# A change to a kernel

A Trainium2 kernel in raw Bass. Each change is traced through the code before it is run; then its result is given, and at the end why.

## The inputs

From the reference program:

~~~python
kernel_name = 'mk_vit_tower_d1_tok_img512_r4_1c4fde'
~~~

The reference program's inputs, by name, type and shape:

~~~text
x: float32 [8, 512, 64, 2]
L0_tok_w1: float32 [64, 8]
L0_tok_w2: float32 [64, 8]
L0_tok_w3: float32 [64, 64]
L0_tok_w4: float32 [64, 8]
L0_tok_w5: float32 [64, 8]
L0_tok_w6: float32 [64, 64]
L0_tok_w7: float32 [64, 8]
L0_tok_w8: float32 [64, 8]
L0_tok_w9: float32 [64, 64]
L0_tok_w10: float32 [64, 8]
L0_tok_w11: float32 [64, 8]
L0_tok_w12: float32 [64, 64]
L0_tok_alpha: float32 [1]
L0_tok_gamma: float32 [1]
L0_attn_norm_g: float32 [128]
L0_attn_norm_b: float32 [128]
L0_attn_W_in: float32 [256, 128]
L0_attn_W_res: float32 [256, 256]
L0_attn_A: float32 [256]
L0_attn_W_B: float32 [256, 128]
L0_attn_w_delta: float32 [128]
L0_attn_b_delta: float32 []
L0_attn_ro_g: float32 [256]
L0_attn_ro_b: float32 [256]
L0_attn_W_ro: float32 [128, 256]
L0_attn_b_ro: float32 [128]
L0_attn_W_gate: float32 [128, 128]
L0_attn_b_gate: float32 [128]
L0_ffn_Wa: float32 [3, 160, 160]
L0_ffn_ba: float32 [3, 160]
L0_ffn_Ws: float32 [3, 160, 160]
L0_ffn_bs: float32 [3, 160]
~~~

## The kernel

This version passes the check below. Parts that the changes do not touch are left out, as marked.

~~~python
from contextlib import ExitStack
import numpy as np
import concourse.bass as bass
from concourse import mybir
F32 = mybir.dt.float32
F16 = mybir.dt.float16
BF16 = mybir.dt.bfloat16
I32 = mybir.dt.int32
ALU = mybir.AluOpType
ACT = mybir.ActivationFunctionType
AX_X = mybir.AxisListType.X
B, L, C = 8, 512, 64
D = C // 8
P = 128
NA = 4
NQ = L // P
NT = NQ * B
H = 256
NH = H // P
# ... lines 20 to 22 left out
AHEAD = 9
# ... lines 24 to 33 left out
REGIONS = 4
# ... lines 35 to 40 left out
def build(nc, x, w_wall, w_mats, w_rows, out):
    ctx = ExitStack()
    with ctx:
# ... lines 44 to 77 left out
        early = ys[:, :, :].rearrange("p n t -> p (n t)")
        x_t = early[:, 0:B * L].rearrange("p (b l) -> p b l", b=B)
        wall_sq = early[:, B * L:B * L + 512]
        rounded = early[:, B * L + 512:B * L + 1024].bitcast(F16).rearrange("p (i l) -> p i l", i=2)
        res_abs = early[:, B * L + 1024:B * L + 1536]
# ... lines 83 to 119 left out
        h_all = sb("h_all", [P, NT, P])
        gate_all = sb("gate_all", [P, NT, P])
        xn = sb("xn", [P, B, 1 + L])
        xd = sb("xd", [P, 2 * P * B])
        z_all = sb("z_all", [P, NT])
# ... lines 125 to 134 left out
        delta = sb("delta", [P, NT])
        sp_tmp = sb("sp_tmp", [P, 3, NT])
# ... lines 137 to 150 left out
        PS = ctx.enter_context(nc.psum_tensor("PS", [P, 8, 512], F32))
        PRE = [PS[:, i, :].rearrange("p (r m t b) -> p r m t b", r=REGIONS, m=NH, b=B) for i in range(2)]
        X = [PS[:, 2 + a, :] for a in range(NA)]
        TURNED16 = X[0].bitcast(F16)[:, 0:P]
        OUT = PS[:, 6, 0:NA * PV].rearrange("p (a w) -> p a w", a=NA)
        SPARE = PS[:, 6, NA * PV:512]
        MISC = PS[:, 7, :]
        SPREAD = MISC[:, 288:292]
        KEPT = MISC[:, 512 - P:512]
# ... lines 160 to 198 left out
        prob_ready = sem("prob_ready")
# ... lines 200 to 219 left out
        xd_ready = sem("xd_ready")
# ... lines 221 to 225 left out
        sigma_ready = sem("sigma_ready")
# ... lines 227 to 243 left out
        gate_scaled = sem("gate_scaled")
        r_diff_ready = sem("r_diff_ready")
        r_blend = sem("r_blend")
        r_base_ready = sem("r_base_ready")
        h2_ready = sem("h2_ready")
        ln_stat_a = sem("ln_stat_a")
        ln_stats = sem("ln_stats")
        ln_var_ready = sem("ln_var_ready")
        ln_pow_ready = sem("ln_pow_ready")
        ln_dev_ready = sem("ln_dev_ready")
        r_out = sem("r_out")
        out_done = sem("out_done")
        halves_moved = sem("halves_moved")
        sigma_third = sem("sigma_third")
        sigma_last = sem("sigma_last")
        sp_first = sem("sp_first")
        ssm_halved = sem("ssm_halved")
        sp_first_ready = sem("sp_first_ready")
        FREE, TWO_FREE, FOUR_FREE, EIGHT_FREE, ROWS_FREE = 1, 2, 4, 8, NH * B
        start_free = (r_dev_ready, ln_stats)
        start_two_free = (ln_dev_ready, readout_scaled, r_gelu, h2_ready)
        def tile_q(j):
            return j // B
        def tiles_at(work, p, newest):
            for lag in range(3):
                j = newest - lag
                if 0 <= j < NT:
                    work(p + STEPS * lag, j)
# ... lines 272 to 277 stand in the diff
        FIRST_READ = FIRST_DECAY + 1
        LAGS = 5
        IN_SCAN = (BODIES - FIRST_READ) * 4
        FULL = NT - B
        SPLIT = NT - B + B // 2
        HALF = P // 2
        THIRD = HALF // 2
        FED_EARLY = STEPS - 4
        assert IN_SCAN == SPLIT
        def h_of(j):
            return h_all[:, j, :] if j < FULL else h_last[:, j - FULL, :]
        def gate_of(j):
            return gate_all[:, j, :] if j < FULL else gate_last[:, j - FULL, :]
        sums_last = [one[:, FULL:NT, :] for one in (h_all, gate_all)]
        def last_quarter(j):
            pair, late = (j - FULL) % (B // 2), (j - FULL) // (B // 2)
            return pair * 2 * P + late * P
        def fed_for(j):
            return (j // 4 if j < FULL else 2 * (NQ - 1) + (j - FULL) // 2 if j < SPLIT else 2 * NQ - 1) * 8 + 8
        def body_readouts(readout, t, i):
            n = (i - FIRST_READ) * 4 + t // 4
            active = range(LAGS) if not isinstance(i, int) else range(min(LAGS, n + 1))
            readout(t % 4, n, (t // 4) % 2, active)
        def rest_of_readouts(readout):
            for n in range(IN_SCAN, NT + LAGS - 1):
                for u in range(4):
                    readout(u, n, n % 2, range(max(0, n - NT + 1), LAGS), alone=True)
        def read_banks(n, e):
# ... lines 306 to 312 left out
        def _(sp):
# ... lines 314 to 317 left out
            sp.wait_ge(h_ready, NT)
            for half in range(2):
                for side in range(2):
                    rows_to, rows_from = (slice(n * HALF, n * HALF + HALF) for n in (side, half))
                    sp.dma_start(h_last[rows_to, half * B // 2:half * B // 2 + B // 2, :],
                                 h_all[rows_from, FULL + side:NT:2, :]).then_inc(halves_moved, 16)
            sp.wait_ge(gate_scaled, NT)
            for half in range(2):
                for side in range(2):
                    rows_to, rows_from = (slice(n * HALF, n * HALF + HALF) for n in (side, half))
                    sp.dma_start(gate_last[rows_to, half * B // 2:half * B // 2 + B // 2, :],
                                 gate_all[rows_from, FULL + side:NT:2, :]).then_inc(halves_moved, 16)
# ... lines 330 to 332 left out
            for j in range(FULL, NT):
# ... lines 334 to 339 left out
            sp.wait_ge(out_done, 16 * (NT + B))
        @block.gpsimd
        def _(pool):
# ... lines 343 to 349 left out
            pool.sem_inc(sigma_ready, ROWS_FREE)
# ... lines 351 to 360 left out
            g.memset(half_col[:, :], 0.5)
            g.memset(exp_up[:, :], SHIFT * float(D) ** -0.5)
            g.memset(minus_one[:, :], -1.0)
            g.memset(xn[:, :, 0:1], 0.0)
            g.memset(keep_row[:, :], KEEP)
            g.memset(r_eps[:, 0:1], H * EPS / LEAK ** 2)
            g.memset(r_eps[:, 1:2], H * EPS)
            g.memset(ro_pair[:, :, P:P + 1], -1.0 / H)
            g.memset(values[:, :, :, C:PV], 1.0).then_inc(const_ready, 1)
            def root(first, last, n):
                pool.wait_ge(sc_step, n)
                g.tensor_tensor(s_two[:, first:last], s_col[:, first:last], minus_half[:, :].to_broadcast([P, last - first]), ALU.pow
                                ).then_inc(sc_root, 1)
            def low_part(j, a):
                pool.wait_ge(prob_ready, j * NA + a + 1)
                if j > 0:
                    pool.wait_ge(pv_done, (j - 1) * NA + a + 1)
                g.tensor_tensor(prob_lo[:, a, :], prob[:, a, :], prob_hi[:, a, :], ALU.subtract).then_inc(prob_lo_ready, 1)
            def norm_root(j):
                pool.wait_ge(stat_ready, j + 1)
                small_j = small[:, j % 2, :]
                g.tensor_tensor(small_j[:, 2:4], small_j[:, 0:2], minus_half[:, :].to_broadcast([P, 2]), ALU.pow).then_inc(norm_ready, 1)
            def gate_scale(j):
                pool.wait_ge(norm_ready, j + 1)
                if j > 1:
                    pool.wait_ge(gate_raw, j - 1)
                small_j = small[:, j % 2, :]
                g.tensor_scalar(small_j[:, 4:5], small_j[:, 0:1], small_j[:, 2:3], small_j[:, 3:4], ALU.mult, ALU.mult
# ... lines 389 to 398 stand in the diff
                pool.wait_ge(mix_made, 1)
                pool.wait_ge(scaled, 2)
                for b in range(B):
                    last = g.tensor_scalar(mix_s[:, b, :], mix[:, :], inv_s[:, b:b + 1], None, ALU.mult)
                last.then_inc(mix_ready, 1)
            root(0, 1, 1)
            pool.wait_ge(rows_loaded, 16)
            g.memset(mix[:, 1:2], 1.0)
            g.memset(mix[:, 3:4], 1.0)
            g.tensor_copy(mix[:, 0:1], alpha_col)
            g.tensor_copy(mix[:, 2:3], gamma_col).then_inc(mix_made, 1)
            root(1, B, 2)
            mixes()
            for j in range(AHEAD - 1):
                for a in range(NA):
                    low_part(j, a)
                norm_root(j)
                gate_scale(j)
            for i in range(FIRST_DECAY):
                for p in range(STEPS):
                    tiles_at(work, p, i + AHEAD)
            def readout(u, n, e, active, alone=False):
                def blend_ends(j):
                    now = h_of(j)
                    if j == FULL:
                        pool.wait_ge(halves_moved, 16 * 8)
                    pool.wait_ge(r_diff_ready, j + 1)
                    g.tensor_tensor(r_diff, r_diff, gate_of(j), ALU.mult
# ... lines 427 to 463 left out
            pool.wait_ge(h_ready, NT)
            pool.wait_ge(gate_scaled, NT)
# ... lines 466 to 473 left out
        def _(act):
# ... lines 475 to 495 left out
                                  ).then_inc(rounded_ready, 1)
            def weights_of(j, a):
                if a == 0:
                    act.wait_ge(turned_ready, j + 1)
                if j > 0:
                    act.wait_ge(prob_lo_ready, (j - 1) * NA + a + 1)
                a_.activation(prob[:, a, :], X[a], ACT.Exp, scale=e_col[:, j % B:j % B + 1], bias=exp_up[:, :])
            def high_part(j, a):
                if j > 0:
                    act.wait_ge(pv_done, (j - 1) * NA + a + 1)
                a_.activation(prob_hi[:, a, :], X[a], ACT.Exp, scale=e_col[:, j % B:j % B + 1], bias=exp_up[:, :]).then_inc(prob_ready, 1)
            def heads(j):
                act.wait_ge(coef_ready, j + 1)
                for k in range(2):
                    last = a_.activation(o_mul[:, k, :], OUT[:, 2 * k, 0:C], ACT.Copy, scale=coef[:, 2 * k:2 * k + 1])
                last.then_inc(o_ready, 1)
            def gate_tanh(j):
                act.wait_ge(gate_raw, j + 1)
                a_.activation(gate_all[:, j, :], gate_pre[:, :], ACT.Tanh, scale=0.5).then_inc(gate_ready, 1)
            def gate_half(j):
                act.wait_ge(gate_ready, j + 1)
                a_.activation(gate_all[:, j, :], gate_all[:, j, :], ACT.Identity, scale=0.5, bias=half_col[:, :]).then_inc(gate_scaled, 1)
            def work(p, j):
                a = of_a(p, 8, 2)
                if a is not None:
                    weights_of(j, a)
                a = of_a(p, 9, 2)
                if a is not None:
# ... lines 524 to 532 stand in the diff
                pre = PRE[t % 2][:, r, :, t // 2, :]
                a_.activation(y16[:, :].rearrange("p (m b) -> p m b", m=NH), pre, ACT.Tanh, scale=back).then_inc(y16_ready, 1)
                a_.activation(ys[:, :, bass.ds(i * STEPS + (1 + t), 1)].rearrange("p (m b) o -> p m (b o)", m=NH), pre,
                              ACT.Tanh, scale=back).then_inc(acted, 1)
                a_.activation(kp[:, :].rearrange("p (m b) -> p m b", m=NH), pre, ACT.Copy, scale=keep_scale
                              ).then_inc(kp_ready, 1)
            for b in range(5):
                square(b)
            evacuate(0, 0)
            evacuate(0, 1)
            for b in range(5, B):
                square(b)
            evacuate(0, 2)
            evacuate(0, 3)
            for j in range(AHEAD - 1):
                weights_of(j, 0)
                weights_of(j, 1)
                high_part(j, 0)
                if j == 0:
                    evacuate(1, 0)
                high_part(j, 1)
                if j == 0:
                    evacuate(1, 1)
                weights_of(j, 2)
                if j + 1 < B:
                    evacuate(j + 1, 2)
                high_part(j, 2)
                weights_of(j, 3)
# ... lines 561 to 569 left out
            for p in range(8, STEPS):
                work(p, AHEAD - 1)
                if p == 13:
                    gate_tanh(AHEAD - 2)
# ... lines 574 to 578 left out
            for i in range(FIRST_DECAY):
                for t in range(STEPS):
                    scan(t, i, i % REGIONS)
                    if t == 5 and i < AHEAD - 1:
# ... lines 583 to 586 left out
                    tiles_at(work, t, i + AHEAD)
# ... lines 588 to 626 left out
            a_.activation(sp_tmp[:, 0, FULL:NT], sp_tmp[:, 0, FULL:NT], ACT.Exp, scale=-1.0).then_inc(sp_ready, 1)
            act.wait_ge(pv_done, NA * NT)
            for t in range(STEPS):
                scan(t, FIRST_DECAY, FIRST_DECAY % REGIONS)
# ... lines 631 to 633 left out
            for i in range(FIRST_READ, BODIES):
                for t in range(STEPS):
                    scan(t, i, i % REGIONS)
# ... lines 637 to 643 left out
        def _(dve):
# ... lines 645 to 660 left out
            def wall_norms():
# ... lines 662 to 668 left out
                seq(v.reduce_max(col_max[:, :], X[0], AX_X))
# ... lines 670 to 681 left out
                    v.tensor_scalar(pick_s[:, k, at], s_col[:, at], pat[:, k:k + 1], None, ALU.mult)
                seq(v.tensor_tensor(s_two[:, at], s_col[:, at], s_col[:, at], ALU.mult))
                v.scalar_tensor_tensor(e_col[:, at], inv_s[:, at], float(D) ** -0.5, inv_s[:, at], ALU.mult, ALU.mult
                                       ).then_inc(scaled, 1)
            def stack(b, k):
                n_ = b * 4 + k
                dve.wait_ge(rounded_ready, n_ + 1)
                if k < 2:
                    out_, exact = (q_stack, k_stack)[k][:, b, :], pick_s[:, k, b:b + 1]
                    v.scalar_tensor_tensor(out_, PS[:, n_ % 2, :], exact, rounded[:, k, :], ALU.mult, ALU.subtract).then_inc(stacked, 1)
                else:
                    vals = values[:, b * NQ + 2 * (k - 2):b * NQ + 2 * (k - 2) + 2, :, :].rearrange("p n a w -> p (n a) w")
                    v.scalar_tensor_tensor(vals[:, :, PV:VW], PS[:, n_ % 2, :].rearrange("p (a c) -> p a c", c=C), s_col[:, b:b + 1],
                                           vals[:, :, 0:C], ALU.mult, ALU.subtract).then_inc(stacked, 1)
            def in_magnitudes():
                seq(v.tensor_scalar(ro_tmp[:, :], in_raw, -1.0, None, ALU.mult))
                seq(v.tensor_tensor(ro_tmp[:, :], ro_tmp[:, :], in_raw, ALU.max))
            def row_bounds():
                v.tensor_tensor(gate_t[:, P:P + 1], cols[:, 0:1], cols[:, 2:3], ALU.mult)
                v.reduce_max(setup[:, 17:18], ro_tmp[:, :], AX_X)
                seq(v.tensor_scalar(setup[:, 20:22], cols[:, 0:2], -1.0, None, ALU.mult))
                seq(v.tensor_tensor(setup[:, 20:22], setup[:, 20:22], cols[:, 0:2], ALU.max))
                v.scalar_tensor_tensor(setup[:, 18:19], setup[:, 20:21], NORM_MAX, setup[:, 21:22], ALU.mult, ALU.add
                                       ).then_inc(bounds_ready, 1)
                v.tensor_tensor(setup[:, 11:12], cols[:, 1:2], cols[:, 2:3], ALU.mult).then_inc(cvec_ready, 1)
            def all_bounds():
                dve.wait_ge(bounds_turned, 1)
# ... lines 709 to 722 stand in the diff
                for m in range(NH):
                    last = v.tensor_scalar(ro_s[:, m, :], ro_raw[:, m, :], ro_g_cols[:, m:m + 1], float(H) ** 0.5, ALU.mult, ALU.mult)
                last.then_inc(ro_scaled, 1)
            def first_states():
                v.memset(y16[:, :], 0.0).then_inc(y16_ready, 1)
                v.memset(y_lo[:, :], 0.0).then_inc(lo_ready, 1)
                v.memset(kp[:, :], 0.0).then_inc(kp_ready, 1)
                v.memset(kp_lo[:, :], 0.0).then_inc(kp_lo_ready, 1)
            def place_keep():
                dve.wait_ge(const_ready, 3)
                v.tensor_copy(KEPT, keep_row[:, :]).then_inc(keep_placed, 1)
            def take_bounds():
                dve.wait_ge(bounds_spread, 1)
                dve.wait_ge(rows_loaded, 16)
                v.tensor_tensor(setup[:, 12:13], SPREAD[:, 3:4], b_delta_col, ALU.add)
                v.tensor_copy(setup[:, 19:22], SPREAD[:, 0:3]).then_inc(bounds_taken, 1)
            def reach_of_sum():
                dve.wait_ge(bounds_taken, 1)
                seq(v.tensor_tensor(setup[:, 22:23], setup[:, 20:21], setup[:, 21:22], ALU.mult))
                seq(v.scalar_tensor_tensor(setup[:, 22:23], setup[:, 22:23], P / H, setup[:, 19:20], ALU.mult, ALU.add))
                seq(v.tensor_scalar(setup[:, 22:23], setup[:, 22:23], 2.0 ** -100, None, ALU.max))
            def powers_of_two():
                seq(v.scalar_tensor_tensor(setup[:, 4:5], setup[:, 22:23], 2.0 ** -12, setup[:, 19:20], ALU.mult, ALU.max))
                for one in (setup[:, 4:5], setup[:, 22:23]):
                    seq(v.tensor_scalar(one.bitcast(I32), one.bitcast(I32), 0x7F800000, None, ALU.bitwise_and))
            def inverse_powers():
                v.reciprocal(setup[:, 5:6], setup[:, 4:5])
# ... lines 750 to 777 left out
            def top_of(j, a):
                dve.wait_ge(scored, j * NA + a + 1)
                v.reduce_max(top[:, a:a + 1], X[a], AX_X).then_inc(top_ready, 1)
# ... lines 781 to 802 left out
            def low_part(j, a):
                dve.wait_ge(prob_ready, j * NA + a + 1)
# ... lines 805 to 836 left out
                b, q = j % B, j // B
                v.tensor_scalar(xn[:, b, 1 + q * P:1 + q * P + P], MISC[:, 0:P], cols[:, 0:1], cols[:, 1:2], ALU.mult, ALU.add).then_inc(xn_ready, 1)
            def difference(j):
                b, q = j % B, j // B
                now, last = (xn[:, b, 1 + q * P - back:1 + q * P - back + P] for back in range(2))
                dst = xd[:, :].rearrange("p (q t b) -> p q t b", q=2, b=B)
                dve.wait_ge(xn_ready, j + 1)
                v.scalar_tensor_tensor(dst[:, q % 2, :, b], last, -KEEP, now, ALU.mult, ALU.add).then_inc(xd_ready, 1)
            def gate_in(j):
                dve.wait_ge(gated, j + 1)
                dve.wait_ge(gscale_ready, j + 1)
                if j > 0:
                    dve.wait_ge(gate_ready, j)
                v.tensor_copy(z_all[:, j:j + 1], MISC[:, P:P + 1])
                v.scalar_tensor_tensor(gate_pre[:, :], MISC[:, 0:P], small[:, j % 2, 4:5], b_gate_row, ALU.mult, ALU.add
                                       ).then_inc(gate_raw, 1)
            def work(p, j):
                a = of_a(p, 1, 1)
                if a is not None:
                    top_of(j, a)
                if p == 5:
                    shift(j)
                    shift_rest(j)
                if p == 21:
                    sums_inverse(j)
                    coefficients(j)
                if p == 6:
                    queries(j)
# ... lines 865 to 881 stand in the diff
                dve.wait_ge(acted, n)
                v.tensor_tensor(y_lo[:, :], ys[:, :, bass.ds(i * STEPS + (1 + t), 1)].rearrange("p n o -> p (n o)"), y16[:, :],
                                ALU.subtract).then_inc(lo_ready, 1)
                dve.wait_ge(kp_ready, n + 1)
                if i < FIRST_DECAY:
                    v.tensor_tensor(kp_lo[:, :].rearrange("p (m b) -> p m b", m=NH), kp[:, :].rearrange("p (m b) -> p m b", m=NH), kp_hi,
                                    ALU.subtract).then_inc(kp_lo_ready, 1)
                else:
                    v.scalar_tensor_tensor(kp_lo[:, :].rearrange("p (m b) -> p m b", m=NH), PRE[t % 2][:, r, :, t // 2, :], setup[:, 24:25],
                                           kp_hi, ALU.mult, ALU.subtract
                                           ).then_inc(kp_lo_ready, 1)
            def softplus_step(k, cols, step, exp_ready):
                z, small_exp, ratio, square, series = z_all[:, cols], sp_tmp[:, 0, cols], sp_tmp[:, 0, cols], sp_tmp[:, 1, cols], sp_tmp[:, 2, cols]
                if k == 4:
                    dve.wait_ge(exp_ready, 1)
                elif k > 0:
                    dve.wait_ge(step, 1 if k == 2 else 2 if k == 3 else k)
                if k == 0:
                    one = v.tensor_scalar(z, z, setup[:, 12:13], None, ALU.add)
                elif k == 1:
                    one = v.tensor_scalar(square, z, -1.0, None, ALU.mult)
                elif k == 2:
                    one = v.tensor_scalar(delta[:, cols], z, 0.0, None, ALU.max)
                elif k == 3:
                    one = v.tensor_tensor(small_exp, z, square, ALU.max)
                elif k == 4:
                    one = v.tensor_scalar(square, small_exp, 2.0, None, ALU.add)
                elif k == 5:
                    one = v.reciprocal(square, square)
                elif k == 6:
                    one = v.tensor_tensor(ratio, small_exp, square, ALU.mult)
                elif k == 7:
                    one = v.tensor_tensor(square, ratio, ratio, ALU.mult)
                elif k == 8:
                    one = v.tensor_scalar(series, square, 1.0 / 15, None, ALU.mult)
                elif k < 15:
                    one = v.scalar_tensor_tensor(series, series, 1.0 / (2 * (15 - k) + 1), square, ALU.add, ALU.mult)
                elif k == 15:
                    one = v.scalar_tensor_tensor(series, series, 1.0, ratio, ALU.add, ALU.mult)
                else:
                    one = v.scalar_tensor_tensor(delta[:, cols], series, 2.0, delta[:, cols], ALU.mult, ALU.add)
                one.then_inc(step, 1)
            def softplus_first(t, i):
                def steps(first, last):
                    for k in range(first, last):
                        softplus_step(k, slice(0, FULL), sp_first, sp_first_ready)
                if (t, i) == (5, 16):
# ... lines 929 to 935 stand in the diff
                    for k in range(first, last):
                        softplus_step(k, slice(FULL, NT), sp_step, sp_ready)
                if (t, i) == (14, FIRST_DECAY - 1):
                    dve.wait_ge(gate_raw, NT)
                    steps(0, 4)
                if (t, i) == (15, FIRST_DECAY - 1):
                    steps(4, 7)
                if i == FIRST_DECAY and t < 3:
                    steps(7 + 3 * t, 10 + 3 * t)
                if (t, i) == (3, FIRST_DECAY):
                    steps(16, 17)
            def sigma_row(m, j, at, size, done, keep=keep_row):
                col = tile_q(j) * P + at
                row = ys[:, bass.ds(m * B + j % B, 1), bass.ds(col + 1, size)].rearrange("p o n -> p (o n)")
                v.tensor_tensor_scan(row, keep[:, 0:size], row, ys[:, bass.ds(m * B + j % B, 1), bass.ds(col, 1)]
                                     .rearrange("p o n -> p (o n)"), ALU.mult, ALU.add).then_inc(done, 1)
            def sigma(t, i):
                def rows_of(j, m, keep):
# ... lines 954 to 961 stand in the diff
                if FIRST_READ <= i < FIRST_READ + 5 and t in late:
                    n = 1 + 3 * (i - FIRST_READ) + late.index(t)
                    rows_of(STEPS + n // NH, n % NH, keep_row)
                if i == BODIES - 4 and t == 7:
                    dve.wait_ge(halves_moved, 16 * 8)
                if i in (BODIES - 4, BODIES - 3) and t in (7, 14):
                    half(2 * (i - BODIES + 4) + (t - 7) // 7)
                if i == BODIES - 2 and t % 4 > 1:
                    half(4 + t // 4 * 2 + t % 4 - 2)
                if i == BODIES - 1 and t in (2, 3, 6, 7):
                    half(12 + (2, 3, 6, 7).index(t))
                if i == BODIES - 1 and t in (0, 1, 4, 5):
                    third((0, 1, 4, 5).index(t))
                if i == BODIES - 1 and t >= 8:
                    third(4 + t - 8)
                    if t >= 12:
                        third(t)
            def last_sums(n, at, size, done):
                m, b = n % NH, n // NH
                dst = sums_last[m].rearrange("p (h k) (s n) -> p h k s n", h=2, s=2)[:, :, b // 2, b % 2, :]
                raw = ys[:, m * B + b, L - P:1 + L]
                first = raw[:, 0:1] if at == 0 else dst[:, (at - 1) // HALF, (at - 1) % HALF:(at - 1) % HALF + 1]
                v.tensor_tensor_scan(dst[:, at // HALF, at % HALF:at % HALF + size], keep_row[:, 0:size], raw[:, 1 + at:1 + at + size], first,
                                     ALU.mult, ALU.add).then_inc(done, 1)
            def half(n):
                dve.wait_ge(sigma_ready, (FULL - B + n // NH) * NH + NH + ROWS_FREE)
                last_sums(n, 0, HALF, sigma_half)
# ... lines 989 to 1014 left out
            for j in range(AHEAD - 1):
# ... lines 1016 to 1060 left out
            hat(AHEAD - 2)
            hat_copy(AHEAD - 2)
            normed(AHEAD - 2)
            difference(AHEAD - 2)
            readout_weights()
            gate_in(AHEAD - 2)
            for a in range(NA - 1):
                low_part(AHEAD - 1, a)
            for i in range(FIRST_DECAY):
                for t in range(STEPS):
                    scan(t, i, i % REGIONS)
                    sigma(t, i)
                    input_rows(t, i)
                    tiles_at(work, t, i + AHEAD)
# ... lines 1075 to 1087 left out
            def feed(s, c):
                if s > 0:
                    recur(s - 1, c)
                elif not (isinstance(c, int) and c == 0):
# ... lines 1092 to 1114 left out
            def blend(j, e):
# ... lines 1116 to 1121 left out
                dve.wait_ge(gate_scaled, NT)
# ... lines 1123 to 1150 left out
            dve.wait_ge(pv_done, NA * NT)
            v.memset(ssm[:, :, 0, :].rearrange("p m (b n) -> p m b n", b=B)[:, :, :, P - 1:P], 0.0).then_inc(ssm_zeroed, 1)
            dve.wait_ge(ssm_zeroed, 1)
            for t in range(STEPS):
                scan(t, FIRST_DECAY, FIRST_DECAY % REGIONS)
                sigma(t, FIRST_DECAY)
                softplus(t, FIRST_DECAY)
# ... lines 1158 to 1160 left out
            for i in range(FIRST_READ, BODIES):
                for t in range(STEPS):
                    scan(t, i, i % REGIONS)
# ... lines 1164 to 1172 left out
                    elif t % 2 == 1 and f < 8 * 2 * NQ:
# ... lines 1174 to 1177 left out
        def _(pe):
# ... lines 1179 to 1214 left out
            def score(j, a):
# ... lines 1216 to 1218 left out
                if j > 0:
                    pe.wait_ge(prob_ready, (j - 1) * NA + a + 1)
                t_.matmul(X[a], q_stack[rows(a), b, q * P:q * P + P], k_stack[rows(a), b, :], start=True, stop=True
# ... lines 1222 to 1225 left out
            def turn_scores(j):
                b = j % B
                pe.wait_ge(q_ready, j + 1)
                for k in range(NQ):
                    for a in range(NA):
                        last = t_.matmul(X[a][:, k * P:k * P + P], k_stack[rows(a), b, k * P:k * P + P], q_tile[rows(a), :],
                                         start=k == 0, stop=k == NQ - 1, skip_group_check=True)
                last.then_inc(turned_ready, 1)
            def weigh_high(j, a):
                b = j % B
                pe.wait_ge(prob_ready, j * NA + a + 1)
                if j > 0 and a == 0:
                    pe.wait_ge(h_ready, j)
                if j < B:
                    pe.wait_ge(stacked, b * 4 + 4)
                for k in range(NQ):
                    lhs, vals = prob_hi[:, a, k * P:k * P + P], values[:, b * NQ + k, a, :]
                    t_.matmul(OUT[:, a, :], lhs, vals[:, 0:PV], start=a == 0 and k == 0, stop=False, skip_group_check=True)
                    t_.matmul(OUT[:, a, 0:C], lhs, vals[:, PV:VW], start=False, stop=False, skip_group_check=True)
            def weigh_low(j, a):
                b = j % B
                pe.wait_ge(prob_lo_ready, j * NA + a + 1)
                for k in range(NQ):
                    last = t_.matmul(OUT[:, a, :], prob_lo[:, a, k * P:k * P + P], values[:, b * NQ + k, a, 0:PV], start=False,
                                     stop=a == NA - 1 and k == NQ - 1, skip_group_check=True)
                last.then_inc(pv_done, 1)
            def turn_hat(j):
# ... lines 1253 to 1259 stand in the diff
            def gate(j):
                pe.wait_ge(hat_copied, j + 1)
                pe.wait_ge(xn_ready, j + 1)
                t_.matmul(MISC[:, 0:P + 1], x_hat_t[:, :], gate_t, start=True, stop=True).then_inc(gated, 1)
            def work(p, j):
                if p == 1:
                    for a in range(NA):
                        score(j, a)
                if p == 6:
                    turn_shift(j)
# ... lines 1270 to 1283 stand in the diff
                dst = PRE[t % 2][:, r, :, t // 2, :]
                def spread_out(wts, st):
                    for k in range(NH):
                        for m in range(NH):
                            t_.matmul(dst[:, m, :], wts[:, k, m * P:m * P + P], st[:, k * B:k * B + B], start=False, stop=False,
                                      skip_group_check=True)
                pe.wait_ge(y16_ready, n)
                spread_out(res_hi, y16)
                spread_out(res_lo, y16)
                pe.wait_ge(kp_ready, n)
                t_.matmul(dst, carry_id_top[:, :], kp_hi, start=False, stop=False,
                          skip_group_check=True)
                pe.wait_ge(lo_ready, n)
                spread_out(res_hi, y_lo)
                pe.wait_ge(kp_lo_ready, n)
                t_.matmul(dst, carry_id[:, :], kp_lo[:, :].rearrange("p (m b) -> p m b", m=NH), start=False, stop=True,
                          skip_group_check=True).then_inc(pre_ready, 1)
            def fill(m, par, i, r, regions=2):
                src = xd[:, :].rearrange("p (i t two b) -> p i two t b", i=2 * B, two=2, b=B)
                first = i % (2 * B)
                t_.matmul(PRE[par][:, r:r + regions, m, :, :], in_t[:, m * P:m * P + P], src[:, first:first + regions, par, :, :],
                          start=r == 0 and m == 0, stop=True, skip_group_check=True)
            def fills(t, i, r):
                if r == REGIONS - 1 and t == 15 and i < BODIES - 1:
                    fill(0, 0, i + 1, 0, 1)
                    fill(1, 0, i + 1, 0, 1)
                elif r < 2 and t in (4, 5, 8, 9):
                    fill((t - 4) // 4, (t - 1) % 2, i + 1, r + 1, 1 + r)
            def scan_body(t, i, r):
                scan(t, i, r)
                if r == 0 and t == 0:
                    fill(0, 1, i, 0, 1)
                    fill(1, 1, i, 0, 1)
                fills(t, i, r)
            def turn_bounds():
                pe.wait_ge(bounds_ready, 1)
                t_.matmul(X[1][0:3, 0:P], setup[:, 16:19], ident[:, :], start=True, stop=True).then_inc(bounds_turned, 1)
            def spread_bounds():
                pe.wait_ge(amax_ready, 1)
                pe.wait_ge(cvec_ready, 1)
                t_.matmul(SPREAD[:, 0:3], ones[0:3, :], bound_diag[0:3, :], start=True, stop=True, skip_group_check=True)
                t_.matmul(SPREAD[:, 3:4], ones[:, :], setup[:, 11:12], start=False, stop=True, skip_group_check=True
                          ).then_inc(bounds_spread, 1)
            def pad(at, size):
                t_.matmul(at[:, 0:size], ident16[:, :], ballast[:, 0:size], start=False, stop=True, skip_group_check=True)
            def pads(t, i):
# ... lines 1330 to 1344 stand in the diff
                            pad(X[1], 500)
                elif t in (8, 9, 10):
                    if early:
# ... lines 1348 to 1356 stand in the diff
                    pad(X[0], 430)
            pe.wait_ge(const_ready, 2)
            pe.wait_ge(ballast_ready, 1)
            for n in range(7):
                keep_clock(X[2])
            pe.wait_ge(walls_squared, 1)
            t_.matmul(X[0], ones[:, :], wall_sq, start=True, stop=True).then_inc(walls_summed, 1)
            sum_energy(0, 1, 0)
            project(0, 0)
            project(0, 1)
            for n in range(4):
                keep_clock(X[2])
            turn_bounds()
            for n in range(4):
                keep_clock(X[2])
            score(0, 0)
            spread_bounds()
            for a in range(1, NA):
                score(0, a)
            project(0, 2)
            pe.wait_ge(keep_placed, 1)
            sum_energy(1, B, 1)
            project(0, 3)
            pe.wait_ge(const_ready, 3)
            turn_shift(0)
            for j in range(AHEAD - 1):
                turn_scores(j)
                if j == 0:
# ... lines 1385 to 1392 left out
                if j == AHEAD - 2:
# ... lines 1394 to 1418 left out
                weigh_high(j, 3)
                if j + 2 < B:
                    project(j + 2, 1)
                else:
                    clock_bank(1, 4)
                weigh_low(j, 3)
                turn_shift(j + 1)
                if j > 0:
                    pe.wait_ge(gate_raw, j)
                    for n in range(2):
                        keep_clock(MISC, 256)
            turn_scores(AHEAD - 1)
            for n in range(4):
                keep_clock(PS[:, 1, :])
            turn_hat(AHEAD - 2)
            for n in range(3):
                keep_clock(PS[:, 1, :])
            weigh_high(AHEAD - 1, 0)
            gate(AHEAD - 2)
            for n in range(4):
                keep_clock(PS[:, 1, :])
            weigh_high(AHEAD - 1, 1)
            for n in range(4):
                keep_clock(PS[:, 1, :])
            weigh_high(AHEAD - 1, 2)
            pe.wait_ge(wt_ready, 2)
            pe.wait_ge(xd_ready, B)
            fill(0, 0, 0, 0, 1)
# ... lines 1447 to 1454 stand in the diff
            def feed(s, c):
                m, k = s // 4, s % 4
                pe.wait_ge(ssm_done, c * 8 + (s - 1) + EIGHT_FREE)
                t_.matmul(PS[:, 6 + s % 2, 0:P], b_t[:, m * P:m * P + P],
                          xn[:, (c % 2) * 4 + k, 1 + half_q(c) * P:1 + half_q(c) * P + P],
                          start=True, stop=True).then_inc(ssm_fed, 1)
            def spread_delta(n):
                c = n // 4
                if c >= 4:
                    pe.wait_ge(decayed, 2 * (c - 4) + 2)
                dst = PS[:, 2 + c % 4, (n % 4) * P:(n % 4) * P + P]
                if n >= FULL:
                    dst = PS[:, 2 + c % 4, :].rearrange("p (k h s n) -> p k h s n", h=2, s=2, n=HALF)[:, n % 4 // 2, :, n % 2, :]
                t_.matmul(dst, delta[:, n:n + 1].to_broadcast([P, P]), ident[:, :],
                          start=True, stop=True).then_inc(spread, 1)
            def read_one(r, m, j, e):
                bank = PS[:, read_banks(j, e) + r, :]
                if j < FULL:
                    src = ys[:, m * B + j % B, 1 + (j // B) * P:1 + (j // B) * P + P] if r == 0 else ssm[:, m, j // B + 1, (j % B) * P:(j % B) * P + P]
                else:
                    at = last_quarter(j)
                    src = sums_last[m][:, j - FULL, :] if r == 0 else ssm[:, m, NQ, at:at + P]
                if m == 0:
                    t_.transpose(bank[:, 0:P], src, ident[:, :])
                one = t_.matmul(bank[:, NH * P:NH * P + P + 1], src, ro_pair[:, m, :], start=m == 0, stop=m == NH - 1, skip_group_check=True)
                if m == 1:
                    one = t_.transpose(bank[:, P:2 * P], src, ident[:, :])
                one.then_inc(read_piece, 1)
            def readout(u, n, e, active, alone=False):
                if 1 in active and u == 0:
                    read_one(1, 1, n - 1, 1 - e)
                if 0 in active and u == 1:
                    if n < FULL:
                        pe.wait_ge(sigma_ready, NH * n + NH + ROWS_FREE)
                    elif n < SPLIT:
# ... lines 1490 to 1492 left out
                    if alone and n == IN_SCAN:
                        pe.wait_ge(ssm_done, NT * NH + EIGHT_FREE)
                    elif alone and n == IN_SCAN + 1:
# ... lines 1496 to 1508 left out
            pe.wait_ge(pv_done, NA * NT)
# ... lines 1510 to 1512 left out
            for t in range(STEPS):
                scan_body(t, FIRST_DECAY, FIRST_DECAY % REGIONS)
# ... lines 1515 to 1520 left out
            for i in range(FIRST_READ, BODIES):
                for t in range(STEPS):
                    scan_body(t, i, i % REGIONS)
# ... lines 1524 to 1567 left out
~~~

## The check

Each version is built for the chip and then run in the instruction-level simulator with its race detector on. The run must end, and the outputs must be finite and agree with the reference within bounds. A version can fail by a data race, a semaphore race, a deadlock, NaN or inf, wrong values, a read of memory that it has not written, or a refusal by the build. The simulator fills memory that was never written with NaN and refuses most reads of bytes that still belong to an earlier tile. The race detector takes semaphore waits and drains, with what follows from them, as order. Queue order serves between TensorE's matmuls and transposes, except in the row-tile case below; on another engine it does not order a compute instruction's write after an earlier compute instruction's read, whatever the distance. It also counts as data races, when nothing orders them, two engines on one PSUM bank and 32-partition quadrant, reads included; two matmuls from different row tiles of one tiling mode into one bank and quadrant; and two Pool instructions in which different Q7 cores both read or both write the same 16 partitions, the cores being counted from each operand's start partition. A wait on an engine's compute instruction covers its earlier compute instructions. Most reads of SBUF or PSUM bytes last written under another tensor's name are refused, padding included.

## Change 1, to the kernel above

~~~diff
--- before.py
+++ after.py
@@ -272,6 +272,10 @@
         def of_a(p, first, step):
             a = (p - first) // step
             return a if 0 <= a < NA and p == first + a * step else None
+        def hat_slot(p, j):
+            return p if j < NT - 1 else p - 1
+        def over_border(j):
+            return j >= AHEAD and (j - AHEAD) % REGIONS == REGIONS - 1
         def half_q(c):
             return c // 2
         FIRST_DECAY = NT - AHEAD + 1
@@ -389,10 +393,10 @@
                                 ).then_inc(gscale_ready, 1)
             def work(p, j):
                 i = j + p // STEPS - AHEAD
-                if p == 24:
+                if p == hat_slot(25, j):
                     pool.wait_ge(lo_ready, i * STEPS + p % STEPS + 2)
                     norm_root(j)
-                if p == 27:
+                if p == hat_slot(28, j):
                     pool.wait_ge(lo_ready, i * STEPS + p % STEPS + 2)
                     gate_scale(j)
             def mixes():
@@ -524,9 +528,9 @@
                     high_part(j, a)
                 if p == 22:
                     heads(j)
-                if p == (30 if j == NT - 1 else 32) and j >= AHEAD - 1:
+                if p == (30 if j == NT - 1 else 33) and j >= AHEAD - 1:
                     gate_tanh(j)
-                if p == (31 if j == NT - 1 else 35) and j >= AHEAD - 1:
+                if p == (31 if j == NT - 1 else 36) and j >= AHEAD - 1:
                     gate_half(j)
             def scan(t, i, r):
                 act.wait_ge(pre_ready, i * STEPS + (t + 1))
@@ -709,14 +713,14 @@
                 seq(v.reduce_max(bound_max[0:3, :], X[1][0:3, 0:P], AX_X))
                 v.tensor_scalar(bound_diag[0:3, :], ident[0:3, 0:3], bound_max[0:3, :], None, ALU.mult).then_inc(amax_ready, 1)
             def input_rows(t, i):
-                if (t, i) == (8, 0):
+                if (t, i) == (9, 0):
                     v.tensor_scalar(inv_a[:, :], a_row, 1e-8, None, ALU.add).then_inc(inv_a_step, 1)
                 for n in range(4):
-                    if (t, i) == ((15, 0), (8, 1), (15, 1), (8, 2))[n]:
+                    if (t, i) == ((6, 1), (9, 1), (6, 2), (9, 2))[n]:
                         dve.wait_ge(inv_a_step, 1)
                         quarter = inv_a[:, n * C:n * C + C]
                         v.reciprocal(quarter, quarter).then_inc(inv_a_step, 1)
-                if (t, i) == (15, 2):
+                if (t, i) == (6, 3):
                     dve.wait_ge(inv_a_step, 5)
                     v.scalar_tensor_tensor(b_t[:, :], b_raw, -1.0, inv_a[:, :], ALU.mult, ALU.mult).then_inc(b_t_ready, 1)
             def readout_gains():
@@ -865,17 +869,18 @@
                 a = of_a(p, 10, 2)
                 if a is not None:
                     low_part(j, a)
-                if p == 22:
+                if p == hat_slot(23, j):
                     head_sums(j)
-                if p == 23:
+                if p == hat_slot(24, j):
                     moments(j)
-                if p == 25:
+                if p == (27 if j < NT - 1 else 25):
                     hat(j)
-                if p == 27:
+                if p == (29 if j < NT - 1 else 27):
                     hat_copy(j)
                     normed(j)
-                if p == 29:
+                if p == (31 if j % B < B - 1 else 29):
                     difference(j)
+                if p == (31 if j < NT - 1 else 29):
                     gate_in(j)
             def scan(t, i, r):
                 n = i * STEPS + (t + 1)
@@ -929,7 +934,7 @@
                     dve.wait_ge(gate_raw, FULL)
                 if t == 5 and 16 <= i < 22:
                     steps(3 * (i - 16), 3 * (i - 16) + 1)
-                if t == 9 and 16 <= i < 22:
+                if t == 11 and 16 <= i < 22:
                     steps(3 * (i - 16) + 1, min(17, 3 * (i - 16) + 3))
             def softplus(t, i):
                 def steps(first, last):
@@ -954,8 +959,8 @@
                     if m == 0:
                         dve.wait_ge(sigma_ready, (j - B) * NH + NH + ROWS_FREE)
                     sigma_row(m, j, 0, P, sigma_ready, keep)
-                if B <= i < FIRST_DECAY and t in (8, 15):
-                    rows_of(i - B, (8, 15).index(t), KEPT)
+                if B <= i < FIRST_DECAY and t in (6, 9):
+                    rows_of(i - B, (6, 9).index(t), KEPT)
                 late = (2, 6, 10)
                 if i == FIRST_DECAY and t == 1:
                     rows_of(STEPS, 0, keep_row)
@@ -1253,7 +1258,7 @@
                 pe.wait_ge(hat_ready, j + 1)
                 pe.wait_ge(keep_placed, 1)
                 if j >= AHEAD + B - 1:
-                    pe.wait_ge(sigma_ready, (j - AHEAD - B + 1) * NH + 1 + ROWS_FREE)
+                    pe.wait_ge(sigma_ready, (j - AHEAD - B + 1) * NH + NH + ROWS_FREE)
                 if j > 0:
                     pe.wait_ge(gate_raw, j)
                 t_.transpose(MISC[:, 0:P], x_hat[:, :], ident[:, :]).then_inc(hat_turned, 1)
@@ -1270,14 +1275,14 @@
                 if p == 7:
                     turn_scores(j)
                 for a in range(NA):
-                    if p == (12, 14, 15, 18)[a]:
+                    if p == ((11, 13, 18, 18) if over_border(j) else (11, 13, 15, 18))[a]:
                         weigh_high(j, a)
                 for a in range(NA):
-                    if p == (16, 16, 19, 19)[a]:
+                    if p == ((17, 19, 19, 20) if over_border(j) else (16, 16, 19, 19))[a]:
                         weigh_low(j, a)
-                if p == 27:
+                if p == hat_slot(28, j):
                     turn_hat(j)
-                if p == 29:
+                if p == hat_slot(30, j):
                     gate(j)
             def scan(t, i, r):
                 n = i * STEPS + (t + 1)
@@ -1330,15 +1335,11 @@
                 j = i + AHEAD
                 tile, early, fill_at = j < NT, j <= NT, i % REGIONS < 2 and t in (4, 5, 8, 9)
                 if t in (0, 2, 3):
-                    if early and (t > 0 or i % REGIONS > 0):
+                    if early and (t == 3 or i % REGIONS > 0):
                         pad(SPARE, 240)
                         pad(SPARE, 220)
-                elif t == 1:
-                    if early:
-                        pe.wait_ge(prob_ready, j * NA)
-                        pad(X[0], 360)
                 elif t in (4, 5, 6, 7):
-                    if tile:
+                    if tile and (t > 4 or i % REGIONS > 0):
                         pe.wait_ge(top_ready, j * NA + 2)
                         pad(X[1], 440)
                         if t == 6 or t < 6 and not fill_at:
@@ -1348,9 +1349,12 @@
                         pe.wait_ge(h_ready, j)
                         for n in range(2 if fill_at else 4):
                             pad(SPARE, 245)
-                elif tile and (t < 15 or i % REGIONS < REGIONS - 1):
+                elif tile and t > 10 and (t < 15 or i % REGIONS < REGIONS - 1):
                     pe.wait_ge(prob_ready, j * NA + 1)
                     pad(X[0], 440)
+                if t == 1 and early and not tile:
+                    pe.wait_ge(prob_ready, j * NA)
+                    pad(X[0], 360)
                 if early and not tile and (4 <= t <= 7 or t >= 11):
                     pe.wait_ge(prob_ready, NT * NA)
                     pad(X[0], 430)
@@ -1447,8 +1451,8 @@
             fill(1, 0, 0, 0, 1)
             for i in range(FIRST_DECAY):
                 for t in range(STEPS):
-                    if t == 15 and i % REGIONS == REGIONS - 1:
-                        pe.wait_ge(xd_ready, min(i + AHEAD, NT))
+                    if t == 15 and i % B == B - 1:
+                        pe.wait_ge(xd_ready, i + 1 + B)
                     scan_body(t, i, i % REGIONS)
                     pads(t, i)
                     tiles_at(work, t, i + AHEAD)
~~~

### Trace

1. The diff in order, facts only.
- Helpers `hat_slot` (slot p, or p-1 for tile 31) and `over_border` (j = 12, 16, 20, 24, 28).
- Pool: `norm_root` 24 to 25 and `gate_scale` 27 to 28; tile 31 stays at 24 and 27. Touches `small`.
- ACT: `gate_tanh` 32 to 33 and `gate_half` 35 to 36; tile 31 stays at 30 and 31.
- DVE `input_rows`: `inv_a`, `b_t` steps move to t = 9 and 6.
- DVE `work`: head_sums 23, moments 24, hat 27, hat_copy/normed 29, difference 31 or 29, gate_in 31; tile 31 keeps its old slots.
- `softplus_first`: t 9 to 11.
- `sigma`: t (8,15) to (6,9), reading KEPT in bank 7.
- `turn_hat`: its sigma_ready wait rises by one.
- PE `work`: weigh_high, weigh_low, turn_hat and gate slots, on banks 6 and 7.
- `pads`: several pads and their waits removed, on SPARE, X[0], X[1].
- PE main loop: `xd_ready` is waited for only at i = 7, 15, 23.

2. Slot arithmetic. `tiles_at` runs tile j at slot p in body i = j - 9 + p//16, step t = p%16. FIRST_DECAY = 32 - 9 + 1 = 24, so i is 0..23. Tile 31 has bodies 22 and 23 only, so any slot of 32 or more would be lost. Its slots are 22, 23, 24, 25, 27, 29, 30 and 31, so none is lost. Tile 30 reaches body 23 at slots 33 and 36 (t = 1, 4). Tile 8 enters the loop at slot 16; `over_border(8)` is false, so its head 3 stays at 18 and its lows at 16, 16, 19, 19. Tile 7 appears only at slots 32 and up, where ACT is guarded by `j >= AHEAD - 1` and the other engines have no slot.

3. Could a moved wait close a cycle with the scan? PE, ACT and DVE each do scan(t) before work at t, so among them a consumer slot after its producer's closes no cycle, and equal slots need a look at the order. For j = 16: coefficients 21, heads 22, head_sums 23, moments 24, norm_root 25, hat 27, turn_hat 28, hat_copy/normed 29, gate 30, gate_in 31, gate_tanh 33, gate_half 36. gate_scale 28 precedes gate_in 31. For j = 31: 21, 22, 22, 23, 24, 25, 27, 27, 29, 29, 30, 31. In the equal pairs the PE or ACT item needs nothing from later on the waiting engine. Pool waits `lo_ready` i*16 + p%16 + 2. The memset gives 1 and each scan gives one, so that is exactly scan t done. No cycle.

4. Backward waits. gate_in(j) needs `gate_ready` j, thus gate_tanh(j-1): body j-8, t = 1, before t = 15 (t = 13 for tile 31). turn_hat(j) needs `gate_raw` j: gate_in(j-1) is in body j-9, t = 15, before body j-8, t = 12. gate_scale(j) needs gate_raw j-1, earlier still. In softplus, `gate_raw` NT at (14,23) follows gate_in(31) at (13,23). `gate_raw` FULL at (5,16) follows gate_in(23) at (15,15).

5. Does `xd_ready` still protect the fills? xd holds 2 quarters of 8 bodies, and body i+1 at i = 7 starts quarter 1, needing tiles 8..15, so 16. The wait is 7 + 1 + 8 = 16. difference(15) has j % B = 7, so slot 29: body 7, t = 13, before PE's t = 15. difference(14) ran at (15,6). At i = 15 the value is 24 with difference(23) at t = 13; at i = 23 it is 32 with difference(31) at t = 13. The dropped waits at i = 3, 11, 19 precede fills of bodies 4, 12, 20, whose quarters were already waited for by `xd_ready, B`, 16 and 24. Fills look ahead only within a group of four bodies, so never over a quarter border early.

6. Overwriting xd: difference(16) writes half 0 at (15,8). Quarter 0's last fill is in body 5, and DVE's scan waits `acted`, which follows `pre_ready` of later matmuls. That orders it.

7. Bank 7. KEPT is read by DVE at t = 6 and 9 of body i for tile i-8, m = 0 and 1. The Trainium skill's PSUM page says two engines in one bank and quadrant collide even at disjoint bytes, so each PE write needs an order. turn_hat(16) in body 8, t = 12 waits (16-16)*2 + 2 + 16 = 18. ROWS_FREE 16 plus tile 0's two rows is 18, reached at t = 9. turn_hat(31), body 23, t = 11 waits 15*2 + 18 = 48, and 16 tiles times 2 plus 16 is 48. The `sigma_ready` wait with the old +1 would not by itself show the t = 9 scan done, though `hat_ready` j + 1, from DVE's later hat(j), does; the new +NH shows it too.

8. Are the sigma inputs ready? Tile 0 at (6,8) reads columns 1..128, written in bodies 0..7, and `acted` in the DVE scan is past those. Tile 8 at body 16 reads 129..256, likewise complete, with row m = 0 waiting on tile 0's rows.

9. Bank 6. For j = 12, highs are at 11, 13, 18, 18 and lows at 17, 19, 19, 20. high_part is at 9, 11, 13, 15 and low_part at 10, 12, 14, 16, all earlier. Each low follows its own high, and high 0 remains first with the only start. weigh_high(j,0) at 11 waits `h_ready` j; head_sums(j-1) is at t = 7 or moments at t = 8 of the same body. Low 3 at t = 4 precedes coefficients at t = 5; the DVE wait line there is left out, but `pv_done` comes in order and the OUT readers kept slots 21 and 22 or moved later. ACT's next high_part at t = 9 waits pv_done. Pads at t = 8..10 wait `h_ready, j`; even if it comes from DVE's t = 8 work, PE's scan(8) is already issued.

10. Removed pads. The t = 1 pad carried `prob_ready, j * NA`; score itself waits (j-1)*NA + a + 1 for each bank, reaching the same count. Each step of t = 4..7 that keeps its X[1] pads has its own top_ready wait. The `t > 10` guard stops t = 1 falling into the X[0] branch. The t = 1 pad for j = 32 keeps its wait. No pad is added.

11. `inv_a`: first inc at (9,0), quarters at (6,1), (9,1), (6,2), (9,2) bring the count to 5, and b_t at (6,3) waits 5. Order holds, and b_t's use in `feed` is after body 23. softplus_first keeps ascending k: t = 5 gives step 3n, t = 11 gives the next two; step 3, which ACT's exp needs, did not move.

12. Could `small` or x_hat be overwritten early? moments(j) reuses tile j-2's half, whose gate_in was a body before. hat(j) follows hat_copy(j-1), and hat_copy(j) follows gate_in(j-1), which waited `gated`. Both close.

13. Weighing: the riskiest new access is the m = 1 KEPT scan at t = 9 against turn_hat's write to bank 7 at t = 12, closed by `sigma_ready ... NH + ROWS_FREE`. Some risk stays in omitted lines. The forecast is a pass.

Verdict before the run: it passes the check (chance of passing: 86 in 100).

### Result

The version passed the check. It also gave the right result on a Trainium2 chip.

## Why change 1 passed

A near version deadlocked:

~~~text
DeadlockException: Deadlock detected!
simulate(): machine quiescent with 64 timeline(s) still parked — deadlock:
  core 0 I-10710: parked on SemWait { wait: SyncWait { sync_type: semaphore, id: 146, ant_name: Some("prob_ready"), wait_mode: sem_ge_imm, wait_value: Some(37), wait_reg: None }, receive_overhead_ns: 29 }
  core 0 I-10
~~~

From that version to this one:

~~~diff
--- before.py
+++ after.py
@@ -879,6 +879,7 @@
                     hat_copy(j)
                     normed(j)
+                if p == (31 if j % B < B - 1 else 29):
+                    difference(j)
                 if p == (31 if j < NT - 1 else 29):
-                    difference(j)
                     gate_in(j)
             def scan(t, i, r):
@@ -1349,5 +1350,5 @@
                         for n in range(2 if fill_at else 4):
                             pad(SPARE, 245)
-                elif tile and (t < 15 or i % REGIONS < REGIONS - 1):
+                elif tile and t > 10 and (t < 15 or i % REGIONS < REGIONS - 1):
                     pe.wait_ge(prob_ready, j * NA + 1)
                     pad(X[0], 440)
@@ -1451,6 +1452,6 @@
             for i in range(FIRST_DECAY):
                 for t in range(STEPS):
-                    if t == 15 and i % REGIONS == REGIONS - 1:
-                        pe.wait_ge(xd_ready, min(i + AHEAD, NT))
+                    if t == 15 and i % B == B - 1:
+                        pe.wait_ge(xd_ready, i + 1 + B)
                     scan_body(t, i, i % REGIONS)
                     pads(t, i)
~~~

Most fragile is the PE queue, where `pads(t, i)` runs before `tiles_at(work, t, i + AHEAD)`. The diff drops the separate `elif t == 1` branch, so t = 1 falls to the last `elif`. Its new guard `t > 10` keeps t = 1 out.

The near version lacked that guard. At body 0, t = 1, j is 9, and PE waits `prob_ready` for 9 × 4 + 1 = 37. Tiles 0 to 8 supply only 36. The 37th comes from `high_part(9, 0)` at slot 9, which needs `score(9, 0)`, and PE issues that at slot 1, behind the pad. The message shows this parked wait: `prob_ready`, `wait_value: Some(37)`. The rule comes from the code: a wait may not stand ahead of the work that leads to its increment on one in-order queue.

The other two hunks remove a second cycle, not run. With `difference` at slot 31, PE at body 3, t = 15 would wait `xd_ready` 12 before `scan_body`, while `difference(11)` follows DVE's scan of that same step. Now `i % B == B - 1` waits only at bodies 7, 15 and 23, and the tile needed there has `j % B` = 7, hence slot 29, t = 13.

The trace in hindsight. The forecast was right. Step 10 decided it by naming the `t > 10` guard, and step 5 closed the `xd_ready` order.

False words:
- Step 5, "Fills look ahead only within a group of four bodies": at r = 3, t = 15 the fill is for body i + 1 in the next group; at i = 7, 15 the wait covers it.
- Step 11, "t = 11 gives the next two": at i = 21 it gives only k = 16.
- Step 12, "whose gate_in was a body before": `gate_in(j-2)` is in body j - 10 and `moments(j)` in body j - 8, two bodies.

Steps 7 and 9 leaned on left-out lines (`turn_shift`, the DVE wait on OUT). The run settles that doubt for the simulator; the chip gave the right result.

To carry over. When an `elif` branch is deleted, check which later branch its index now falls into and whether that branch's wait precedes, on the same queue, the work that leads to the increment. When a producer slot moves later, recheck each wait placed before the scan of the same step.
